# A change to a kernel

A Trainium2 kernel in Tile for eight cores. Each change is traced through the code before it is run; then its result is given, and at the end why.

## The inputs

From the reference program:

~~~python
kernel_name = 'mk_adj_resnorm_d4_adj_r2_9e31ba'
~~~

The reference program's inputs, by name, type and shape, before any split over the cores:

~~~text
x: bfloat16 [4096, 64]
adj: bfloat16 [4096, 4096]
L0_gnn_W: bfloat16 [64, 64]
L0_gnn_b: bfloat16 [64]
L1_gnn_W: bfloat16 [64, 64]
L1_gnn_att_self: bfloat16 [8, 8]
L1_gnn_att_neigh: bfloat16 [8, 8]
L1_gnn_bias: bfloat16 [8, 8]
L2_gnn_weight: bfloat16 [4, 64, 64]
~~~

## The kernel

This version passes the check below.

~~~python
from concourse import mybir, bass
BF = mybir.dt.bfloat16
F32 = mybir.dt.float32
AF = mybir.ActivationFunctionType
ALU = mybir.AluOpType
AX = mybir.AxisListType
ET = mybir.EngineType
CORES = [list(range(8))]
RCL = 1.0e13
N_ACT, N_POOL = 100, 40
EVACS = {2 * k + 1: (3 + (k + 1) // 2, (k + 1) % 2) for k in range(9)}
DMA_JT = [jt for jt in range(3, 32) if jt % 4 != 1]
FILL_AHEAD, ADD_AHEAD = 7, 4
EARLY = {jt: 1 for jt in DMA_JT if jt < 8}
BIG = 1.0e30
N_SAFE = 30.0
def input_shard_spec():
    return {"x": (("core_a", "core_b", "hbm"), None)}
def plan_units():
    plan, a_done, p_done = [], 0, 0
    for jt in range(32):
        a_want = 4 if jt < 4 or jt > 30 else 16 + (N_ACT - 20) * (jt - 3) / 27 - a_done
        n_act = max(0, min(4, round(a_want)))
        a_done += n_act
        p_want = N_POOL * min(1.0, (jt + 1.5) / 28) - p_done
        n_pool = max(0, min(4, round(p_want))) if jt < 29 else 0
        p1 = min(n_pool, 4 - n_act)
        p0 = 0 if jt in DMA_JT else n_pool - p1
        p_done += p0 + p1
        plan.append((n_act, p0, p1))
    return plan
def kernel(tc, ins, outs):
    nc = tc.nc
    x, adj, out = ins["x"], ins["adj"], outs[0]
    V, S, G, T, SP = nc.vector, nc.scalar, nc.gpsimd, nc.tensor, nc.sync
    with tc.sbuf_pool(name="big", bufs=1) as big, tc.sbuf_pool(name="small", bufs=1) as sm, \
         tc.psum_pool(name="pa", bufs=1) as psa, tc.psum_pool(name="pb", bufs=5) as psb, \
         tc.manual_schedule(engines={ET.PE, ET.DVE, ET.Activation, ET.Pool, ET.SP}):
        wf_cm = tc.sbuf_pool(name="wf", bufs=1)
        wfp = wf_cm.__enter__()
        acp_cm = tc.sbuf_pool(name="acp", bufs=1)
        acp = acp_cm.__enter__()
        S.preload_act_table_set("natural_log_exp_and_others")
        a_n = [big.tile([128, 4, 512], BF, name=f"a_n{R}") for R in range(8)]
        at = [big.tile([128, 4, 512], BF, name=f"at{R}") for R in range(8)]
        ac = [acp.tile([128, 4, 512], BF, name=f"ac{R}") for R in range(8)]
        pid = SP.partition_id()
        adjc = adj[:, bass.ds(pid * 512, 512)].rearrange("(r p t) j -> p r t j", p=128, t=4)
        adjr = adj[bass.ds(pid * 512, 512), :].rearrange("(p t) j -> p t j", t=4)
        xb0 = sm.tile([128, 4, 64], BF, name="xb0")
        S.dma_start(out=xb0[:], in_=x[:, :].rearrange("(p t) f -> p t f", t=4))
        w0 = sm.tile([64, 64], BF, name="w0")
        S.dma_start(out=w0[:], in_=ins["L0_gnn_W"][:, :])
        w1 = sm.tile([64, 80], BF, name="w1")
        S.dma_start(out=w1[:, 0:64], in_=ins["L1_gnn_W"][:, :])
        for R in range(8):
            SP.dma_start(out=ac[R][:], in_=adjc[:, R, :, :])
        for R in range(2):
            SP.dma_start(out=a_n[R][:], in_=adjr[:, :, R * 512:(R + 1) * 512])
        asn = sm.tile([64, 2], BF, name="asn")
        G.dma_start(out=asn[:, 0:1], in_=ins["L1_gnn_att_self"][:, :].rearrange("h d -> (h d)").unsqueeze(1))
        G.dma_start(out=asn[:, 1:2], in_=ins["L1_gnn_att_neigh"][:, :].rearrange("h d -> (h d)").unsqueeze(1))
        b0 = sm.tile([128, 64], BF, name="b0")
        G.dma_start(out=b0[:], in_=ins["L0_gnn_b"][:].unsqueeze(0).to_broadcast((128, 64)))
        b1 = sm.tile([1, 64], BF, name="b1")
        G.dma_start(out=b1[:], in_=ins["L1_gnn_bias"][:, :].rearrange("h d -> (h d)").unsqueeze(0))
        w2 = sm.tile([128, 4, 64], BF, name="w2")
        for half in range(2):
            G.dma_start(out=w2[64 * half:64 * half + 64, :, :], in_=ins["L2_gnn_weight"][:, :, :].rearrange("k i o -> i k o"))
        ident = sm.tile([128, 128], BF, name="ident")
        V.memset(ident[:], 1.0)
        hm = sm.tile([64, 8], F32, name="hm")
        V.memset(hm[:], 1.0)
        G.affine_select(out=ident[:], in_=ident[:], pattern=[[-1, 128]], compare_op=ALU.is_equal, fill=0.0, base=0, channel_multiplier=1)
        G.affine_select(out=hm[:], in_=hm[:], pattern=[[-8, 8]], compare_op=ALU.is_ge, fill=0.0, base=0, channel_multiplier=1)
        G.affine_select(out=hm[:], in_=hm[:], pattern=[[8, 8]], compare_op=ALU.is_ge, fill=0.0, base=7, channel_multiplier=-1)
        eps = sm.tile([128, 1], F32, name="eps")
        V.memset(eps[:], 1e-5)
        nbig = sm.tile([128, 1], F32, name="nbig")
        V.memset(nbig[:], -BIG)
        ones = sm.tile([128, 128], BF, name="ones")
        V.memset(ones[:], 1.0)
        zeros = sm.tile([128, 512], BF, name="zeros")
        V.memset(zeros[:], 0.0)
        sel = sm.tile([128, 4, 9], BF, name="sel")
        V.tensor_copy(out=sel[:], in_=ident[:].rearrange("p (q e) -> p q e", q=4)[:, :, 0:9])
        xwf = sm.tile([128, 4, 64], F32, name="xwf")
        xg = [[sm.tile([128, 8, 2, 64], BF, name=f"xg{i}{hf}") for hf in range(2)] for i in range(3)]
        xo = sm.tile([128, 8, 4, 64], BF, name="xo")
        gth = sm.tile([128, 8, 4, 8], BF, name="gth")
        gv = sm.tile([128, 8, 4, 145], BF, name="gv")
        def half(tl, hf):
            return tl[:, 2 * hf:2 * hf + 2, :]
        pools = [sm]
        def small(name, shape, dt=F32):
            return pools[-1].tile(shape, dt, name=name)
        wcount = [0]
        def warm(n):
            if n <= 0:
                return
            wcount[0] += 1
            pw = psb.tile([128, 512], F32, name="pt")
            for _ in range(n):
                T.matmul(pw[:], lhsT=ident[:], rhs=zeros[:], start=True, stop=True)
        def ln_stats(xin, st, mv):
            for t in range(4):
                V.bn_stats(out=st[:, t, :], in_=xin[:, t, :])
            for t in range(4):
                V.bn_aggr(out=mv[:, t, :], in_=st[:, t, :])
        def ln_rstd(mv, rs):
            S.activation(out=rs[:], in_=mv[:, :, 1], func=AF.Ln, bias=eps[:])
            S.activation(out=rs[:], in_=rs[:], func=AF.Exp, scale=-0.5)
        def ln_apply(xin, mean, rs, o, hf):
            for t in (2 * hf, 2 * hf + 1):
                V.tensor_scalar(out=o[:, t, :], in0=xin[:, t, :], scalar1=mean(t), scalar2=rs[:, t:t + 1], op0=ALU.subtract, op1=ALU.mult)
        shared = [gth[:], gv[:], xo[:]] + [g[:] for pair in xg for g in pair]
        with tc.collective(replica_groups=CORES, shared_outs=shared, sems=15) as cc:
            sems = list(cc.sems)
            def ag(o, i):
                s = sems.pop()
                inc = cc.remote_dma_broadcast_einops(o, i, remote_sem=s, repeat="R P T F -> S P R T F")
                cc.wait_inc(s, inc, acquire=[o])
            pwt = psa.tile([64, 64], BF, name="b0")
            T.transpose(pwt[:], w1[:, 0:64], ident[0:64, 0:64])
            wt = small("wt", [64, 64], BF)
            V.tensor_copy(out=wt[:], in_=pwt[:])
            pxt = psa.tile([64, 512], BF, name="b0")
            for t in range(4):
                T.transpose(pxt[:, t * 128:(t + 1) * 128], xb0[:, t, :], ident[:])
            xt0 = small("xt0", [64, 512], BF)
            V.tensor_copy(out=xt0[:], in_=pxt[:])
            pxw = psa.tile([128, 4, 64], F32, name="b1")
            for t in range(4):
                T.matmul(pxw[:, t, :], lhsT=xt0[:, t * 128:(t + 1) * 128], rhs=w0[:], start=True, stop=True)
            V.tensor_copy(out=xwf[:], in_=pxw[:])
            asel = small("asel", [64, 16], BF)
            V.tensor_tensor(out=asel[:, 0:8], in0=hm[:], in1=asn[:, 0:1].to_broadcast((64, 8)), op=ALU.mult)
            V.tensor_tensor(out=asel[:, 8:16], in0=hm[:], in1=asn[:, 1:2].to_broadcast((64, 8)), op=ALU.mult)
            pwa = psa.tile([64, 16], F32, name="b1")
            T.matmul(pwa[:], lhsT=wt[:], rhs=asel[:], start=True, stop=True)
            V.tensor_copy(out=w1[:, 64:80], in_=pwa[:])
            wrep = small("wrep", [64, 8, 128], BF)
            V.tensor_copy(out=wrep[:], in_=w1[:, 64:72].unsqueeze(2).to_broadcast((64, 8, 128)))
            b1x = small("b1x", [1, 4, 80], BF)
            V.memset(b1x[:], 0.0)
            V.tensor_copy(out=b1x[:, :, 0:64], in_=b1[:].unsqueeze(1).to_broadcast((1, 4, 64)))
            wc01 = small("wc01", [128, 64], BF)
            V.tensor_copy(out=wc01[0:64, :], in_=w2[0:64, 0, :])
            V.tensor_tensor(out=wc01[64:128, :], in0=w2[64:128, 1, :], in1=w2[64:128, 3, :], op=ALU.subtract)
            wc3 = small("wc3", [128, 64], BF)
            V.tensor_scalar(out=wc3[:], in0=w2[:, 3, :], scalar1=2.0, scalar2=None, op0=ALU.mult)
            pdeg = psa.tile([128, 4], F32, name="b2")
            T.matmul(pdeg[:], lhsT=ident[:], rhs=zeros[:, 0:4], start=True, stop=False, skip_group_check=True)
            for R in range(8):
                for u in range(4):
                    for t in range(4):
                        T.matmul(pdeg[:, t:t + 1], lhsT=ac[R][:, u, t::4], rhs=ones[:, 0:1], start=False, stop=R == 7 and u == 3, skip_group_check=True)
            deg = small("deg", [128, 4])
            msk = small("msk", [128, 4])
            dinv = small("dinv", [128, 4])
            zb = small("zb", [128, 4, 64], BF)
            V.tensor_scalar(out=deg[:], in0=pdeg[:], scalar1=1.0, scalar2=1e-18, op0=ALU.add, op1=ALU.max)
            V.tensor_scalar(out=msk[:], in0=pdeg[:], scalar1=-1.0, scalar2=None, op0=ALU.is_gt)
            S.activation(out=deg[:], in_=deg[:], func=AF.Ln)
            S.activation(out=deg[:], in_=deg[:], func=AF.Exp, scale=-0.5)
            V.tensor_tensor(out=xwf[:], in0=xwf[:], in1=msk[:].unsqueeze(2).to_broadcast((128, 4, 64)), op=ALU.mult)
            for hf in range(2):
                V.tensor_tensor(out=half(zb, hf), in0=half(xwf, hf), in1=deg[:, 2 * hf:2 * hf + 2].unsqueeze(2).to_broadcast((128, 2, 64)), op=ALU.mult)
                ag(xg[0][hf][:], half(zb, hf))
            V.tensor_tensor(out=dinv[:], in0=deg[:], in1=msk[:], op=ALU.mult)
            V.tensor_copy(out=a_n[2][:, 0, 0:1], in_=zb[:, 2, 0:1])
            for R in range(2, 8):
                SP.dma_start(out=a_n[R][:], in_=adjr[:, :, R * 512:(R + 1) * 512])
            def transposes(R, engs):
                for h2 in range(2):
                    pt = psb.tile([128, 2, 512], BF, name="pt")
                    for u in range(2):
                        for t in range(4):
                            T.transpose(pt[:, u, t * 128:(t + 1) * 128], a_n[R][:, t, 2 * h2 + u::4], ident[:])
                    if engs[h2] == "v":
                        V.tensor_copy(out=at[R][:, 2 * h2:2 * h2 + 2, :], in_=pt[:])
                    else:
                        S.copy(out=at[R][:, 2 * h2:2 * h2 + 2, :], in_=pt[:])
            for R in range(2):
                transposes(R, "va")
            wtiles = {}
            def new_fill(jt):
                wtiles[jt, 0] = wfp.tile([128, 4, 512], BF, name="wf", bufs=9)
                return wtiles[jt, 0]
            def minus_big(eng, jt, w, q):
                if eng is V:
                    V.tensor_scalar(out=w[:, q, :], in0=at[jt // 4][:, jt % 4, :], scalar1=1.0, scalar2=BIG, op0=ALU.subtract, op1=ALU.mult)
                else:
                    S.activation(out=w[:, q, :], in_=at[jt // 4][:, jt % 4, :], func=AF.Identity, scale=BIG, bias=nbig[:])
            for jt, by_act in EARLY.items():
                w = new_fill(jt)
                for q in range(4):
                    minus_big(S if q < by_act else V, jt, w, q)
            psum0 = [psa.tile([128, 2, 64], F32, name=f"b{1 + k}") for k in range(2)]
            for k in range(2):
                T.matmul(psum0[k][:].rearrange("p t f -> p (t f)"), lhsT=ident[:], rhs=half(zb, k).rearrange("p t f -> p (t f)"), start=True, stop=False, skip_group_check=True)
            for hf in range(2):
                for t in range(4):
                    for R in range(8):
                        for u in range(2):
                            T.matmul(psum0[t // 2][:, t % 2, :], lhsT=ac[R][:, 2 * hf + u, t::4], rhs=xg[0][hf][:, R, u, :], start=False, stop=hf == 1 and R == 7 and u == 1, skip_group_check=True)
            acp_cm.__exit__(None, None, None)
            h0 = small("h0", [128, 4, 64])
            x1b = small("x1b", [128, 4, 64], BF)
            x1f = small("x1f", [128, 4, 64])
            st0, mv0, rs0 = small("st0", [128, 4, 6]), small("mv0", [128, 4, 2]), small("rs0", [128, 4])
            def tr_half(R, h2, eng):
                pt = psb.tile([128, 2, 512], BF, name="pt")
                for u in range(2):
                    for t in range(4):
                        T.transpose(pt[:, u, t * 128:(t + 1) * 128], a_n[R][:, t, 2 * h2 + u::4], ident[:])
                (V.tensor_copy if eng == "v" else S.copy)(out=at[R][:, 2 * h2:2 * h2 + 2, :], in_=pt[:])
            for hf in range(2):
                V.tensor_tensor(out=half(h0, hf), in0=psum0[hf][:], in1=dinv[:, 2 * hf:2 * hf + 2].unsqueeze(2).to_broadcast((128, 2, 64)), op=ALU.mult)
                if hf:
                    V.bn_aggr(out=mv0[:, 0, :], in_=st0[:, 0, :])
                V.tensor_tensor(out=half(h0, hf), in0=half(h0, hf), in1=b0[:].unsqueeze(1).to_broadcast((128, 2, 64)), op=ALU.add)
                if hf:
                    V.bn_aggr(out=mv0[:, 1, :], in_=st0[:, 1, :])
                V.scalar_tensor_tensor(out=half(h0, hf), in0=half(h0, hf), scalar=0.0, in1=half(xb0, hf), op0=ALU.max, op1=ALU.add)
                for t in (2 * hf, 2 * hf + 1):
                    V.bn_stats(out=st0[:, t, :], in_=h0[:, t, :])
            for t in (2, 3):
                V.bn_aggr(out=mv0[:, t, :], in_=st0[:, t, :])
            tr_half(2, 0, "a")
            ln_rstd(mv0, rs0)
            tr_half(2, 1, "a")
            tr_half(3, 0, "a")
            acc = [psa.tile([128, 512], F32, name=("b0", "b1")[g]) for g in range(2)]
            for g in range(2):
                T.matmul(acc[g][:], lhsT=ident[:], rhs=zeros[:], start=True, stop=False, skip_group_check=True)
            po = psa.tile([128, 4, 72], F32, name="b2")
            T.matmul(po[:].rearrange("p t f -> p (t f)"), lhsT=ident[:], rhs=zeros[:, 0:288], start=True, stop=False, skip_group_check=True)
            pxt1 = psb.tile([64, 512], BF, name="pt")
            xt1 = small("xt1", [64, 512], BF)
            pf = psb.tile([128, 4, 80], F32, name="pt")
            T.matmul(pf[:].rearrange("p t f -> p (t f)"), lhsT=ones[0:1, :], rhs=b1x[:].rearrange("p t f -> p (t f)"), start=True, stop=False, skip_group_check=True)
            for hf in range(2):
                ln_apply(h0, lambda t: mv0[:, t, 0:1], rs0, x1b, hf)
                for t in (2 * hf, 2 * hf + 1):
                    T.transpose(pxt1[:, t * 128:(t + 1) * 128], x1b[:, t, :], ident[:])
            for hf in range(2):
                V.tensor_copy(out=xt1[:, 256 * hf:256 * hf + 256], in_=pxt1[:, 256 * hf:256 * hf + 256])
                for t in (2 * hf, 2 * hf + 1):
                    T.matmul(pf[:, t, :], lhsT=xt1[:, t * 128:(t + 1) * 128], rhs=w1[:], start=False, stop=True, skip_group_check=True)
            beta, rr, thf = small("beta", [128, 4, 8]), small("rr", [128, 4, 8]), small("thf", [128, 4, 8])
            payt = small("payt", [128, 4, 8], BF)
            payv = small("payv", [128, 4, 145], BF)
            ag(xo[:], x1b[:])
            S.activation(out=thf[:], in_=pf[:, :, 72:80], func=AF.Exp, scale=-0.8)
            S.activation(out=beta[:], in_=pf[:, :, 72:80], func=AF.Exp)
            S.activation(out=rr[:], in_=pf[:, :, 64:72], func=AF.Exp, scale=0.8)
            V.tensor_scalar(out=payt[:], in0=thf[:], scalar1=-1.0, scalar2=None, op0=ALU.mult)
            ag(gth[:], payt[:])
            diag = small("diag", [128, 4, 4, 128], BF)
            def make_diag(k):
                if k >= 2:
                    G.tensor_tensor(out=diag[:, :, k, :], in0=ident[:].unsqueeze(1).to_broadcast((128, 4, 128)), in1=rr[:, :, 4 + k:5 + k].to_broadcast((128, 4, 128)), op=ALU.mult)
                    return
                for t in range(4):
                    V.tensor_scalar(out=diag[:, t, k, :], in0=ident[:], scalar1=rr[:, t, 4 + k:5 + k], scalar2=None, op0=ALU.mult)
            rb = [sm.tile([128, 4, 512], BF, name=f"rb{g}") for g in range(2)]
            def rb_pe(g, q):
                pr = psb.tile([128, 512], F32, name="pt")
                T.matmul(pr[:], lhsT=wrep[:, 4 * g + q, :], rhs=xt1[:], start=True, stop=True)
                S.activation(out=rb[g][:, q, :], in_=pr[:], func=AF.Exp, scale=0.8)
            def rb_clamp(g):
                V.tensor_scalar(out=rb[g][:], in0=rb[g][:], scalar1=RCL, scalar2=1.0 / RCL, op0=ALU.min, op1=ALU.max)
            for q in range(4):
                rb_pe(0, q)
            for q in range(4):
                rb_pe(1, q)
            payV = payv[:, :, 0:72].rearrange("p t (h e) -> p t h e", e=9)
            payD = payv[:, :, 72:144].rearrange("p t (h e) -> p t h e", e=9)
            fv = pf[:, :, 0:64].rearrange("p t (h d) -> p t h d", d=8)
            V.tensor_tensor(out=payV[:, :, :, 0:8], in0=fv, in1=beta[:].unsqueeze(3).to_broadcast((128, 4, 8, 8)), op=ALU.mult)
            V.tensor_copy(out=payV[:, :, :, 8], in_=beta[:])
            V.tensor_scalar(out=rr[:], in0=rr[:], scalar1=RCL, scalar2=1.0 / RCL, op0=ALU.min, op1=ALU.max)
            make_diag(0)
            make_diag(1)
            big_n, flag = small("big_n", [128, 4, 8]), small("flag", [1, 1], mybir.dt.int32)
            flag_p = small("flag_p", [128, 1], BF)
            S.activation(out=big_n[:], in_=pf[:, :, 72:80], func=AF.Square)
            V.tensor_reduce(out=payv[:, :, 144], in_=big_n[:], axis=AX.X, op=ALU.max)
            G.tensor_tensor(out=payD, in0=payV, in1=thf[:].unsqueeze(3).to_broadcast((128, 4, 8, 9)), op=ALU.mult)
            ag(gv[:], payv[:])
            make_diag(2)
            make_diag(3)
            rb_clamp(0)
            wk_cm = tc.sbuf_pool(name="work", bufs=1)
            wk = wk_cm.__enter__()
            gthv = gth[:].rearrange("p r t h -> p (r t) h")
            def dve_ts(jt, g, qs):
                w = wtiles[jt, g]
                for q in qs:
                    src = w if g == 0 and jt in DMA_JT else rb[g]
                    V.tensor_scalar(out=w[:, q, :], in0=src[:, q, :], scalar1=gthv[:, jt, 4 * g + q:4 * g + q + 1], scalar2=0.0, op0=ALU.add, op1=ALU.max)
            def mask(jt, g, npool, n):
                w = wtiles[jt, g]
                a = at[jt // 4][:, jt % 4, :].unsqueeze(1)
                if npool:
                    G.tensor_tensor(out=w[:, 0:npool, :], in0=w[:, 0:npool, :], in1=a.to_broadcast((128, npool, 512)), op=ALU.mult)
                if n > npool:
                    V.tensor_tensor(out=w[:, npool:n, :], in0=w[:, npool:n, :], in1=a.to_broadcast((128, n - npool, 512)), op=ALU.mult)
            def act_unit(jt, k):
                pd = psb.tile([128, 512], F32, name="pt")
                for t in range(4):
                    T.matmul(pd[:, t * 128:(t + 1) * 128], lhsT=a_n[jt // 4][:, t, jt % 4::4], rhs=diag[:, t, k, :], start=True, stop=True)
                S.activation(out=wtiles[jt, 1][:, k, :], in_=pd[:], func=AF.Relu, bias=gthv[:, jt, 4 + k:5 + k])
            def final(jt, g):
                w = wtiles[jt, g]
                for q in range(4):
                    h = 4 * g + q
                    T.matmul(acc[g][32 * q:32 * q + 9, :], lhsT=gv[:, jt // 4, jt % 4, 9 * h:9 * h + 9], rhs=w[:, q, :], start=False, stop=False, skip_group_check=True, tile_position=(0, 32 * q))
            def delta(jt):
                for t in range(4):
                    T.matmul(po[:, t, :], lhsT=at[jt // 4][:, jt % 4, t * 128:(t + 1) * 128], rhs=gv[:, jt // 4, jt % 4, 72:144], start=False, stop=False, skip_group_check=True)
            def fill(jt):
                w = new_fill(jt)
                minus_big(V, jt, w, 0)
                SP.dma_start(out=w[:, 1:4, :], in_=w[:, 0:1, :].to_broadcast((128, 3, 512)))
            def add(jt):
                G.dma_start(out=wtiles[jt, 0][:], in_=rb[0][:], accum_op=ALU.add)
            def exact_attention():
                with tc.sbuf_pool(name="exact", bufs=1) as ex:
                    w1n = ex.tile([64, 8, 128], BF, name="w1n")
                    V.tensor_copy(out=w1n[:], in_=w1[:, 72:80].unsqueeze(2).to_broadcast((64, 8, 128)))
                    xat = ex.tile([64, 8, 512], BF, name="xat")
                    fj, nj = ex.tile([128, 8, 4, 8, 9], BF, name="fj"), ex.tile([128, 8, 4, 8], F32, name="nj")
                    V.memset(fj[:], 1.0)
                    bias = b1x[:].rearrange("p t f -> p (t f)")
                    def project(lhs):
                        pn = psb.tile([128, 4, 80], F32, name="pt")
                        T.matmul(pn[:].rearrange("p t f -> p (t f)"), lhsT=ones[0:1, :], rhs=bias, start=True, stop=False, skip_group_check=True)
                        for t in range(4):
                            T.matmul(pn[:, t, :], lhsT=lhs[:, t * 128:(t + 1) * 128], rhs=w1[:], start=False, stop=True, skip_group_check=True)
                        return pn
                    for R in range(8):
                        px = psb.tile([64, 512], BF, name="pt")
                        for t in range(4):
                            T.transpose(px[:, t * 128:(t + 1) * 128], xo[:, R, t, :], ident[:])
                        V.tensor_copy(out=xat[:, R, :], in_=px[:])
                        pn = project(xat[:, R, :])
                        for t in range(4):
                            V.tensor_copy(out=fj[:, R, t, :, 0:8], in_=pn[:, t, 0:64].rearrange("p (h d) -> p h d", d=8))
                        V.tensor_copy(out=nj[:, R, :, :], in_=pn[:, :, 72:80])
                    own = ex.tile([128, 4, 8], F32, name="own")
                    V.tensor_copy(out=own[:], in_=project(xt1)[:, :, 64:72])
                    mx = ex.tile([128, 4, 8, 8], F32, name="mx")
                    nrep = ex.tile([128, 8, 512], F32, name="nrep")
                    neg = ex.tile([128, 4, 512], F32, name="neg")
                    val = ex.tile([128, 512], F32, name="val")
                    for R in range(8):
                        for h in range(8):
                            pr = psb.tile([128, 512], F32, name="pt")
                            T.matmul(pr[:], lhsT=w1n[:, h, :], rhs=xat[:, R, :], start=True, stop=True)
                            S.copy(out=nrep[:, h, :], in_=pr[:])
                        V.tensor_scalar(out=neg[:].rearrange("p t (u c) -> p t u c", u=4), in0=a_n[R][:].rearrange("p t (c u) -> p t u c", u=4), scalar1=1.0, scalar2=1.0e10, op0=ALU.subtract, op1=ALU.mult)
                        for t in range(4):
                            for h in range(8):
                                V.tensor_tensor(out=val[:], in0=nrep[:, h, :], in1=neg[:, t, :], op=ALU.add)
                                V.tensor_reduce(out=mx[:, t, h, R:R + 1], in_=val[:], axis=AX.X, op=ALU.max)
                    m = ex.tile([128, 4, 8], F32, name="m")
                    V.tensor_reduce(out=m[:], in_=mx[:], axis=AX.X, op=ALU.max)
                    V.tensor_tensor(out=m[:], in0=m[:], in1=own[:], op=ALU.add)
                    V.scalar_tensor_tensor(out=m[:], in0=m[:], scalar=0.2, in1=m[:], op0=ALU.mult, op1=ALU.max)
                    srep, mrep = nrep, ex.tile([128, 8, 512], F32, name="mrep")
                    dm = ex.tile([128, 128], BF, name="dm")
                    for h in range(8):
                        pr = psb.tile([128, 512], F32, name="pt")
                        T.matmul(pr[:], lhsT=wrep[:, h, :], rhs=xt1[:], start=True, stop=True)
                        S.copy(out=srep[:, h, :], in_=pr[:])
                        pm = psb.tile([128, 512], F32, name="pt")
                        for t in range(4):
                            V.tensor_scalar(out=dm[:], in0=ident[:], scalar1=m[:, t, h:h + 1], scalar2=None, op0=ALU.mult)
                            T.matmul(pm[:, t * 128:(t + 1) * 128], lhsT=ones[:], rhs=dm[:], start=True, stop=True)
                        S.copy(out=mrep[:, h, :], in_=pm[:])
                    wx = ex.tile([128, 512], BF, name="wx")
                    T.matmul(po[:].rearrange("p t f -> p (t f)"), lhsT=ident[:], rhs=zeros[:, 0:288], start=True, stop=False, skip_group_check=True)
                    for R in range(8):
                        V.tensor_scalar(out=neg[:], in0=at[R][:], scalar1=1.0, scalar2=1.0e10, op0=ALU.subtract, op1=ALU.mult)
                        for u in range(4):
                            for h in range(8):
                                V.tensor_scalar(out=val[:], in0=srep[:, h, :], scalar1=nj[:, R, u, h:h + 1], scalar2=None, op0=ALU.add)
                                V.scalar_tensor_tensor(out=val[:], in0=val[:], scalar=0.2, in1=val[:], op0=ALU.mult, op1=ALU.max)
                                V.tensor_tensor(out=val[:], in0=val[:], in1=mrep[:, h, :], op=ALU.subtract)
                                V.tensor_tensor(out=val[:], in0=val[:], in1=neg[:, u, :], op=ALU.add)
                                S.activation(out=wx[:], in_=val[:], func=AF.Exp)
                                for t in range(4):
                                    T.matmul(po[:, t, 9 * h:9 * h + 9], lhsT=wx[:, t * 128:(t + 1) * 128], rhs=fj[:, R, u, h, :], start=False, stop=R == 7 and u == 3, skip_group_check=True)
            plan = plan_units()
            todo, ready, deltas = [], [], list(range(32))
            for jt in range(FILL_AHEAD):
                if jt in DMA_JT and jt not in EARLY:
                    fill(jt)
            for jt in range(ADD_AHEAD):
                if jt in DMA_JT:
                    add(jt)
            for jt in range(32):
                n_act, p0, p1 = plan[jt]
                if jt + ADD_AHEAD in DMA_JT:
                    add(jt + ADD_AHEAD)
                ev = None
                if jt in EVACS:
                    R, h2 = EVACS[jt]
                    ev = psb.tile([128, 2, 512], BF, name="pt")
                    for u in range(2):
                        for t in range(4):
                            T.transpose(ev[:, u, t * 128:(t + 1) * 128], a_n[R][:, t, 2 * h2 + u::4], ident[:])
                for g in range(2):
                    if (jt, g) not in wtiles:
                        wtiles[jt, g] = wk.tile([128, 4, 512], BF, name=f"w{g}", bufs=4 + 2 * g)
                for k in range(4 - n_act, 4):
                    act_unit(jt, k)
                dma = jt in DMA_JT
                new = [] if dma else [(jt, 0, p0, 4)]
                if jt + FILL_AHEAD in DMA_JT and jt + FILL_AHEAD not in EARLY:
                    fill(jt + FILL_AHEAD)
                dve_ts(jt, 0, range(4))
                if jt == 0:
                    rb_clamp(1)
                if jt == 14:
                    V.tensor_reduce(out=flag_p[:], in_=gv[:, :, :, 144], axis=AX.XY, op=ALU.max)
                    V.tensor_scalar(out=flag_p[:], in0=flag_p[:], scalar1=-1.0, scalar2=None, op0=ALU.is_gt)
                    pfl = psb.tile([1, 1], F32, name="pt")
                    T.matmul(pfl[:], lhsT=flag_p[:], rhs=ones[:, 0:1], start=True, stop=True)
                    V.tensor_scalar(out=flag[:], in0=pfl[:], scalar1=0.0, scalar2=None, op0=ALU.is_gt)
                if dma:
                    ready.append((jt, 0))
                if n_act < 4:
                    dve_ts(jt, 1, range(4 - n_act))
                    new.append((jt, 1, p1, 4 - n_act))
                else:
                    ready.append((jt, 1))
                if ev is not None:
                    V.tensor_copy(out=at[R][:, 2 * h2:2 * h2 + 2, :], in_=ev[:])
                for args in todo:
                    mask(*args)
                    ready.append(args[:2])
                todo = new
                if jt % 2 == 1:
                    while ready and ready[0][0] <= jt - (3 if jt < 31 else 2):
                        final(*ready.pop(0))
                    while deltas and deltas[0] <= (jt - 1 if jt < 27 else jt + 2):
                        delta(deltas.pop(0))
            for t in range(4):
                G.tensor_scalar(out=x1f[:, t, :], in0=h0[:, t, :], scalar1=mv0[:, t, 0:1], scalar2=rs0[:, t:t + 1], op0=ALU.subtract, op1=ALU.mult)
            for args in todo:
                mask(*args)
                ready.append(args[:2])
            for d in deltas:
                delta(d)
            for args in ready:
                final(*args)
            wk_cm.__exit__(None, None, None)
            wf_cm.__exit__(None, None, None)
            tail_cm = tc.sbuf_pool(name="tail", bufs=1)
            pools.append(tail_cm.__enter__())
            accs = [[small(f"accs{g}{hf}", [128, 256], BF) for hf in range(2)] for g in range(2)]
            h1 = small("h1", [128, 4, 64])
            x2f, x2b = small("x2f", [128, 4, 64]), small("x2b", [128, 4, 64], BF)
            st1, mv1, rs1 = small("st1", [128, 4, 6]), small("mv1", [128, 4, 2]), small("rs1", [128, 4])
            rden = small("rden", [128, 4, 8])
            for hf in range(2):
                (V.tensor_copy if hf == 0 else S.copy)(out=accs[0][hf][:], in_=acc[0][:, 256 * hf:256 * hf + 256])
            for hf in range(2):
                (V.tensor_copy if hf == 0 else S.copy)(out=accs[1][hf][:], in_=acc[1][:, 256 * hf:256 * hf + 256])
            for hf in range(2):
                for t in range(2):
                    for g in range(2):
                        T.matmul(po[:, 2 * hf + t, 36 * g:36 * g + 36], lhsT=accs[g][hf][:, t * 128:(t + 1) * 128], rhs=sel[:].rearrange("p q e -> p (q e)"), start=False, stop=True, skip_group_check=True)
            unsafe = nc.values_load(flag[0:1, 0:1], engines=[ET.PE, ET.DVE, ET.Activation, ET.Pool], min_val=0, max_val=1)
            with tc.If(unsafe > 0):
                exact_attention()
            warm(12)
            for k in range(3):
                for hf in range(2):
                    ts = slice(2 * hf, 2 * hf + 2)
                    pov = po[:, ts, :].rearrange("p t (h e) -> p t h e", e=9)
                    if k == 0:
                        V.reciprocal(out=rden[:, ts, :], in_=pov[:, :, :, 8])
                    elif k == 1:
                        V.tensor_tensor(out=half(h1, hf).rearrange("p t (h d) -> p t h d", d=8), in0=pov[:, :, :, 0:8], in1=rden[:, ts, :].unsqueeze(3).to_broadcast((128, 2, 8, 8)), op=ALU.mult)
                    else:
                        V.scalar_tensor_tensor(out=half(h1, hf), in0=half(h1, hf), scalar=0.0, in1=half(x1f, hf), op0=ALU.max, op1=ALU.add)
            ln_stats(h1, st1, mv1)
            ln_rstd(mv1, rs1)
            for hf in range(2):
                ln_apply(h1, lambda t: mv1[:, t, 0:1], rs1, x2b, hf)
                ag(xg[1][hf][:], half(x2b, hf))
            def spmm(src, names=("pt", "pt")):
                pa = [(psb if n == "pt" else psa).tile([128, 2, 64], F32, name=n) for n in names]
                for k in range(2):
                    T.matmul(pa[k][:].rearrange("p t f -> p (t f)"), lhsT=ident[:], rhs=zeros[:, 0:128], start=True, stop=False, skip_group_check=True)
                for hf in range(2):
                    for t in range(4):
                        for R in range(8):
                            for u in range(2):
                                T.matmul(pa[t // 2][:, t % 2, :], lhsT=at[R][:, 2 * hf + u, t * 128:(t + 1) * 128], rhs=src[hf][:, R, u, :], start=False, stop=hf == 1 and R == 7 and u == 1, skip_group_check=True)
                return pa
            pout = [psa.tile([128, 2, 64], F32, name=f"b{k}") for k in range(2)]
            for k in range(2):
                T.matmul(pout[k][:].rearrange("p t f -> p (t f)"), lhsT=ident[:], rhs=zeros[:, 0:128], start=True, stop=False, skip_group_check=True)
            for hf in range(2):
                ln_apply(h1, lambda t: mv1[:, t, 0:1], rs1, x2f, hf)
            c01 = small("c01", [128, 4, 128], BF)
            V.tensor_copy(out=c01[:, :, 0:64], in_=x2b[:])
            pa = spmm(xg[1])
            t1b = small("t1b", [128, 4, 64], BF)
            for hf in range(2):
                V.tensor_copy(out=half(t1b, hf), in_=pa[hf][:])
                ag(xg[2][hf][:], half(t1b, hf))
            V.tensor_copy(out=c01[:, :, 64:128], in_=t1b[:])
            pc = psb.tile([128, 512], BF, name="pt")
            for t in range(4):
                T.transpose(pc[:, t * 128:(t + 1) * 128], c01[:, t, :], ident[:])
            c01t = small("c01t", [128, 512], BF)
            S.copy(out=c01t[:], in_=pc[:])
            pa = spmm(xg[2])
            t2b = small("t2b", [128, 4, 64], BF)
            for hf in range(2):
                V.scalar_tensor_tensor(out=half(t2b, hf), in0=pa[hf][:], scalar=2.0, in1=half(x2f, hf), op0=ALU.mult, op1=ALU.subtract)
                ag(xg[0][hf][:], half(t2b, hf))
            for t in range(4):
                T.matmul(pout[t // 2][:, t % 2, :], lhsT=c01t[:, t * 128:(t + 1) * 128], rhs=wc01[:], start=False, stop=False, skip_group_check=True)
            pc2 = psb.tile([64, 512], BF, name="pt")
            for t in range(4):
                T.transpose(pc2[:, t * 128:(t + 1) * 128], t2b[:, t, :], ident[:])
            t2t = small("t2t", [64, 512], BF)
            S.copy(out=t2t[:], in_=pc2[:])
            for t in range(4):
                T.matmul(pout[t // 2][:, t % 2, :], lhsT=t2t[:, t * 128:(t + 1) * 128], rhs=w2[0:64, 2, :], start=False, stop=False, skip_group_check=True)
            pT = [psb.tile([128, 256], F32, name="pt") for k in range(2)]
            for hf in range(2):
                for k in range(2):
                    for R in range(8):
                        for u in range(2):
                            T.matmul(pT[k][64 * u:64 * u + 64, :], lhsT=xg[0][hf][:, R, u, :], rhs=at[R][:, 2 * hf + u, 256 * k:256 * k + 256], start=hf == 0 and R == 0, stop=hf == 1 and R == 7)
            t3t = [small(f"t3t{k}", [128, 256], BF) for k in range(2)]
            V.tensor_copy(out=t3t[0][:], in_=pT[0][:])
            S.copy(out=t3t[1][:], in_=pT[1][:])
            for t in range(4):
                T.matmul(pout[t // 2][:, t % 2, :], lhsT=t3t[t // 2][:, (t % 2) * 128:(t % 2 + 1) * 128], rhs=wc3[:], start=False, stop=True, skip_group_check=True)
            warm(14)
            h2, x3f, x3b = small("h2", [128, 4, 64]), small("x3f", [128, 4, 64]), small("x3b", [128, 4, 64], BF)
            st2, mv2, rs2 = small("st2", [128, 4, 6]), small("mv2", [128, 4, 2]), small("rs2", [128, 4])
            for hf in range(2):
                V.tensor_tensor(out=half(h2, hf), in0=pout[hf][:], in1=half(x2f, hf), op=ALU.add)
                for t in (2 * hf, 2 * hf + 1):
                    V.bn_stats(out=st2[:, t, :], in_=h2[:, t, :])
                for t in (2 * hf, 2 * hf + 1):
                    V.bn_aggr(out=mv2[:, t, :], in_=st2[:, t, :])
            ln_rstd(mv2, rs2)
            for hf in range(2):
                ln_apply(h2, lambda t: mv2[:, t, 0:1], rs2, x3b, hf)
                ag(xg[1][hf][:], half(x3b, hf))
            for hf in range(2):
                ln_apply(h2, lambda t: mv2[:, t, 0:1], rs2, x3f, hf)
            y = small("y", [128, 4, 64])
            V.tensor_scalar(out=y[:], in0=x3f[:], scalar1=0.9, scalar2=1.0, op0=ALU.mult, op1=ALU.add)
            st3, mv3, rs3 = small("st3", [128, 4, 6]), small("mv3", [128, 4, 2]), small("rs3", [128, 4])
            ln_stats(y, st3, mv3)
            ln_rstd(mv3, rs3)
            pa = spmm(xg[1])
            pr = small("pr", [128, 4, 64])
            outer, mean = small("outer", [128, 4]), small("mean", [128, 4])
            ob = small("ob", [128, 4, 64], BF)
            for hf in range(2):
                ts = slice(2 * hf, 2 * hf + 2)
                for t in (2 * hf, 2 * hf + 1):
                    V.tensor_tensor_reduce(out=pr[:, t, :], in0=pa[hf][:, t % 2, :], in1=x3f[:, t, :], scale=1.0, scalar=0.0, op0=ALU.mult, op1=ALU.add, accum_out=outer[:, t:t + 1])
                V.scalar_tensor_tensor(out=mean[:, ts], in0=outer[:, ts], scalar=-0.01, in1=mv3[:, ts, 0], op0=ALU.mult, op1=ALU.add)
                V.scalar_tensor_tensor(out=mean[:, ts], in0=outer[:, ts], scalar=0.01, in1=mean[:, ts], op0=ALU.mult, op1=ALU.add)
                ln_apply(y, lambda t: mean[:, t:t + 1], rs3, ob, hf)
                ag(xo[:, :, ts, :], half(ob, hf))
        SP.dma_start(out=out[:, :].rearrange("(r p t) f -> p r (t f)", p=128, t=4), in_=xo[:].rearrange("p r t f -> p r (t f)"))
        tail_cm.__exit__(None, None, None)
~~~

## The check

Each version is built for the chip and then run in the instruction-level simulator with its race detector on. The run must end, and the outputs must be finite and agree with the reference within bounds. A version can fail by a data race, a semaphore race, a deadlock, NaN or inf, wrong values, a read of memory that it has not written, or a refusal by the build. The simulator fills memory that was never written with NaN and refuses most reads of bytes that still belong to an earlier tile. Tile gives a tile its slot at its first write; tiles of one tag take their slots in the order in which the code first writes them, while other ready work may be reordered; a deadlock over slots is found when the kernel is built.

## Change 1, to the kernel above

~~~diff
--- before.py
+++ after.py
@@ -426,7 +426,7 @@
                     rb_clamp(1)
                 if jt == 14:
                     V.tensor_reduce(out=flag_p[:], in_=gv[:, :, :, 144], axis=AX.XY, op=ALU.max)
-                    V.tensor_scalar(out=flag_p[:], in0=flag_p[:], scalar1=-1.0, scalar2=None, op0=ALU.is_gt)
+                    V.tensor_scalar(out=flag_p[:], in0=flag_p[:], scalar1=N_SAFE * N_SAFE, scalar2=None, op0=ALU.is_gt)
                     pfl = psb.tile([1, 1], F32, name="pt")
                     T.matmul(pfl[:], lhsT=flag_p[:], rhs=ones[:, 0:1], start=True, stop=True)
                     V.tensor_scalar(out=flag[:], in0=pfl[:], scalar1=0.0, scalar2=None, op0=ALU.is_gt)
@@ -510,6 +510,8 @@
                 ln_apply(h1, lambda t: mv1[:, t, 0:1], rs1, x2f, hf)
             c01 = small("c01", [128, 4, 128], BF)
             V.tensor_copy(out=c01[:, :, 0:64], in_=x2b[:])
+            x1_seen = small("x1_seen", [128, 1], BF)
+            V.tensor_copy(out=x1_seen[:], in_=xo[:, 7, 3, 63:64])
             pa = spmm(xg[1])
             t1b = small("t1b", [128, 4, 64], BF)
             for hf in range(2):
~~~

### Trace

1. Hunk one, at `jt == 14`: the `V.tensor_scalar` on `flag_p` ([128, 1] BF) compares with `N_SAFE * N_SAFE` = 900.0 instead of -1.0; `pfl`, `flag` and `tc.If(unsafe > 0)` follow from it. Hunk two, after the `c01` copy: a new tile `x1_seen` [128, 1] BF in the tail pool, and a V copy into it from `xo[:, 7, 3, 63:64]`. No semaphore or PSUM bank is added.

2. What did -1.0 do? Column 144 of `gv` is the row maximum of `Square`, so it is at least 0 and every `flag_p` was 1; `pfl` was 128 and `flag` 1. The exact branch always ran, restarting `po` with `start=True`. Now it runs only if some neighbour score has a magnitude above 30. The fast result in `po`, overwritten before, therefore becomes the output for ordinary scores, so its arithmetic has to be checked.

3. With s the own score and n the neighbour's, `rr` = e^(0.8s), `thf` = e^(-0.8n), `beta` = e^n. exp(leaky(s+n)) = e^(0.2s) · e^n · max(e^(0.8s), e^(-0.8n)), and the maximum is relu(rr - thf) + thf. The factor e^(0.2s) cancels in the quotient. `payV` is beta·(f, 1); `payD` is that times `thf`; `gth` holds -thf. `final` sums relu times payV, and `delta` sums adjacency times payD. The identity holds.

4. Do the three ways of building w agree? DMA tiles start at (a-1)·1e30, 0 or -1e30; `add` accumulates rb; `dve_ts` adds -thf and clips, giving zero for a non-edge. Other tiles use rb, clip, then `mask` multiplies by a. `act_unit` forms a·rr through `diag` and Relu with bias -thf: a=0 gives relu of a negative, zero. All three agree.

5. Coverage: jt=0 has n_act 4, so head group 1 is entirely ACT units and goes to `ready`; group 0 is masked through `todo`. A middle trip with n_act below 4 sends heads 0..3-n_act through `dve_ts` and mask and the rest through ACT. After jt=31 the leftover `todo`, `deltas` and `ready` are drained. Each pair (jt, g) gets one `final`, each jt one `delta`.

6. Do the sums land? `acc[g]` is started over all 128 partitions with zeros, then heads go to partitions 32q..32q+8. `sel` takes row 32q+e to column 9q+e, so `po[:, t, 36g:36g+36]` receives heads 4g..4g+3. `po` was started once over 288 columns; the later matmuls have `start=False`, and the PSUM page of the Trainium skill says these add where the bit is set. The denominator at e=8 is positive for any row with an edge. bf16 rounding in rb and gth stays relative and averages over neighbours; layer normalisation follows.

7. Is `flag` sound? bf16 max, is_gt 900, matmul against ones, is_gt 0: 0 or 1 in int32, within `min_val=0, max_val=1`. Every core reduces all eight blocks of `gv`, so the branches match across cores, and the branch contains no collective.

8. What went with the skipped body? The reads of `xo` by `T.transpose(px..., xo[:, R, t, :]...)`, the only use of the first broadcast. Could the closing `ag(xo[:, :, ts, :], ...)` from a peer then overtake that broadcast, or the wait on it be missed? The new copy reads `xo` on V, so it needs `cc.wait_inc(s, inc, acquire=[o])` for the whole of `xo`, all eight senders.

9. On V the copy stands before `t1b`, whose `ag(xg[2]...)` follows. A peer computes its second spmm only after receiving every core's t1b, and reaches `ob` two exchanges later. So each final write to `xo` comes after the copy's read and after the first broadcast landed everywhere.

10. Operands: SBUF to SBUF, same dtype, 128 partitions, both from partition 0: legal for VectorE. `xo` is written by the x1b broadcast before the read. The tail grows by a few bytes; summing the big, small, tail and exact pools gives roughly 194 KiB of about 208 usable. Semaphores: 2+1+1+1+2+2+2+2+2 = 15, matching `sems=15`, with none reused.

11. Waiting cycle? The x1b broadcast was issued long before, ahead of gth and gv, so the copy cannot hold V for something behind it.

12. Forecast: the riskiest new access is the reuse of `xo` with the branch skipped, closed by `V.tensor_copy(out=x1_seen[:], ...)` ahead of `t1b`. The residual doubt is fast-path accuracy and how waits inside a skipped branch are merged. A pass is expected.

Verdict before the run: it passes the check (chance of passing: 87 in 100).

### Result

The version passed the check.

## Why change 1 passed

A near version failed with a data race:

~~~text
concourse.bass_interp.WorkerRaceCondition: Worker process crashed during simulation: 1 (exit code 1), 3 (exit code 1), 4 (exit code 1), 6 (exit code 1)
Worker 1 raised bass_rust.RaceCondition: Multi-core race on xo_191: prior op issued by core 0, current op issued by core 7 (detected on core 0)
WRITE(xo_191) without proper synchronization with prior op READ(xo_191) which is core 0 Pool instruction #76, but this WRITE is only synchronized with core 0 Pool instructions through #75.
[cut]
~~~

From that version to this one:

~~~diff
--- before.py
+++ after.py
@@ -512,5 +512,5 @@
             V.tensor_copy(out=c01[:, :, 0:64], in_=x2b[:])
             x1_seen = small("x1_seen", [128, 1], BF)
-            G.tensor_copy(out=x1_seen[:], in_=xo[:, 7, 3, 63:64])
+            V.tensor_copy(out=x1_seen[:], in_=xo[:, 7, 3, 63:64])
             pa = spmm(xg[1])
             t1b = small("t1b", [128, 4, 64], BF)
~~~

With the threshold at 900 the body of `exact_attention` is skipped whenever no squared neighbour score exceeds it, and with it `T.transpose(px..., xo[:, R, t, :], ident[:])`, before this change the only reader of the first `xo` broadcast. `cc.wait_inc(s, inc, acquire=[o])` executes nothing by itself; this core's later accesses to `xo` wait for the count. The weak place is the last `ag(xo[:, :, ts, :], half(ob, hf))`, where peers write this core's `xo` again.

`V.tensor_copy(out=x1_seen[:], in_=xo[:, 7, 3, 63:64])` keeps it right. It waits for the first broadcast, and it stands on Vector ahead of the copies into `t1b`, which are then sent. A peer's final send depends on that exchange, so its write is ordered behind the read.

The near version put the same copy on `G`. The message names a WRITE of `xo_191` by core 7 against core 0's "READ(xo_191) which is core 0 Pool instruction #76", synchronised only through #75. The read is this copy: no other Pool instruction in the code reads `xo`, and the copy reads block 7, which core 7 writes. Nothing sent later consumes `x1_seen`, and no later Pool computation feeds a send, so nothing the peers receive covers that Pool read. The rule, from code and message, is that a peer's write must be ordered behind the local read by something later sent.

Omitting the copy altogether: not run.

On a chip. No chip run of this version is shown, and a pass in the simulator leaves that open.

The trace in hindsight. Step 9 decided it: the Vector copy precedes `t1b`, and the peers' last write depends on `t1b` from every core. Step 8 asked the right question and step 7 correctly found the branches equal on all cores.

Step 10's count 2+1+1+1+2+2+2+2+2 = 15 is right: `xg[0]`, `xo`, `gth`, `gv`, `xg[1]`, `xg[2]`, `xg[0]`, `xg[1]`, `xo`. Its "roughly 194 KiB" was stated without a sum; the printed shapes of those four pools add up to about 191 KiB, below 208 either way, and the growth is small.

If the test's inputs skip the branch, which the printed result does not show, the pass settles for them the doubt about fast-path accuracy and the doubt about waits inside a skipped branch.

To carry over. When a change skips the only reader of a broadcast buffer that peers write again, check that some remaining read acquires it and that this read is ordered, by its engine, before data whose arrival the peers' next write depends on.
